# Ordering of the shift and score matmuls on the exp PSUM banks in the first attention pass

A Trainium2 kernel in raw Bass, reviewed for correctness before it was run.

## The reference

~~~python
import numpy as np
import jax
import jax.numpy as jnp
def _softmax(x, axis=-1):
    return jax.nn.softmax(x, axis=axis)
def _gelu(x):
    return jax.nn.gelu(x, approximate=True)
def _silu(x):
    return jax.nn.silu(x)
def _sigmoid(x):
    return jax.nn.sigmoid(x)
def _layernorm(x, axis=-1, eps=1e-05):
    m = jnp.mean(x, axis=axis, keepdims=True)
    v = jnp.var(x, axis=axis, keepdims=True)
    return (x - m) / jnp.sqrt(v + eps)
def _scatter_add(tgt, idx, src, axis=0):
    return tgt.at[idx].add(src)
def _segment_sum(src, seg, n):
    return jax.ops.segment_sum(src, seg, n)
kernel_name = 'mk_flamingo_gated_d2_seqx_r4_d2bd43'
def setup_inputs(seed: int=0):
    np.random.seed(seed)
    _w = jnp.asarray
    def _rec_inputs():
        import jax
        import jax.numpy as jnp
        _rk = jax.random.key(seed)
        x = -0.0002928 + 1 * jax.random.normal(jax.random.fold_in(_rk, 1), (128, 128, 256), jnp.float32)
        _lenS = 128 - jax.random.randint(jax.random.fold_in(_rk, 7), (128,), 0, max(1, 128 // 4) + 1, jnp.int32)
        _lenS2 = 128 - jax.random.randint(jax.random.fold_in(_rk, 8), (128,), 0, max(1, 128 // 4) + 1, jnp.int32)
        _ctx_1024P = jax.random.normal(jax.random.fold_in(_rk, 11), (128, 16, 256), jnp.float32)
        _ctx_1024c = jax.random.dirichlet(jax.random.fold_in(_rk, 511), 0.3 * jnp.ones((16,), jnp.float32), (128, 128))
        _ctx_1024t = jnp.einsum('bsk,bkd->bsd', _ctx_1024c, _ctx_1024P)
        _ctx_1024t = _ctx_1024t * jax.lax.rsqrt(jnp.mean(jnp.square(_ctx_1024t)) + 1e-12) * 0.953939
        ctx_1024 = -1.39393e-06 + 0.999914 * (_ctx_1024t + 0.3 * jax.random.normal(jax.random.fold_in(_rk, 611), (128, 128, 256), jnp.float32))
        _validS = jnp.arange(128)[None, :] < _lenS[:, None]
        _validS2 = jnp.arange(128)[None, :] < _lenS2[:, None]
        _causal = jnp.tril(jnp.ones((128, 128), dtype=bool))
        mask_BxSxS2_ik1 = jnp.where(jnp.broadcast_to(_validS2[:, None, :], (128, 128, 128)), 1, 0).astype(jnp.int32)
        _g = jax.random.normal(jax.random.fold_in(_rk, 9001), (2, 2), jnp.float32)
        _g = jnp.sign(_g) * jnp.maximum(jnp.abs(_g), 1.0) + (_g == 0) * 1.0
        g_xattn = _g[0]
        g_ffn = _g[1]
        return (x, ctx_1024, mask_BxSxS2_ik1, g_xattn, g_ffn)
    x, ctx_1024, mask_BxSxS2_ik1, g_xattn, g_ffn = _rec_inputs()
    def _L0_xattn_setup():
        import jax, jax.numpy as jnp
        import numpy as np
        HEADS = 16
        key = jax.random.key(seed)
        k1, k2, k3 = jax.random.split(key, 3)
        B, S, D = (2, 512, 256)
        return {'query': jax.random.normal(k1, (B, S, D), dtype=jnp.float32), 'key': jax.random.normal(k2, (B, S, D), dtype=jnp.float32), 'value': jax.random.normal(k3, (B, S, D), dtype=jnp.float32)}
    _L0_xattn_all = _L0_xattn_setup()
    _L0_xattn_in = {k: v for k, v in _L0_xattn_all.items() if k in ()}
    del _L0_xattn_all
    def _L0_ffn_setup():
        import jax, jax.numpy as jnp
        import numpy as np
        FEATURES = 256
        D_IN = 256
        def fp8_gemm_optimized(x, input_scale, kernel, kernel_scale):
            s_in = input_scale[0]
            s_k = kernel_scale[0]
            x_q = (x.astype(jnp.float32) / s_in).astype(jnp.float8_e4m3fn)
            k_q = (kernel.astype(jnp.float32) / s_k).astype(jnp.float8_e4m3fn)
            y = jnp.dot(x_q.astype(jnp.float32), k_q.astype(jnp.float32), preferred_element_type=jnp.float32)
            return y * (s_in * s_k)
        key = jax.random.key(seed)
        kx, kk, kb = jax.random.split(key, 3)
        x = jax.random.normal(kx, (4, 2048, D_IN), dtype=jnp.float32)
        limit = np.sqrt(6.0 / (D_IN + FEATURES)).astype(np.float32)
        kernel = jax.random.uniform(kk, (D_IN, FEATURES), dtype=jnp.float32, minval=-limit, maxval=limit).astype(jnp.bfloat16)
        input_scale = jnp.ones((1,), dtype=jnp.float32)
        kernel_scale = jnp.ones((1,), dtype=jnp.float32)
        bias = jnp.zeros((FEATURES,), dtype=jnp.bfloat16)
        return {'x': x, 'kernel': kernel, 'input_scale': input_scale, 'kernel_scale': kernel_scale, 'bias': bias}
    _L0_ffn_all = _L0_ffn_setup()
    _L0_ffn_in = {k: v for k, v in _L0_ffn_all.items() if k in ('kernel', 'input_scale', 'kernel_scale', 'bias')}
    del _L0_ffn_all
    def _L1_xattn_setup():
        import jax, jax.numpy as jnp
        import numpy as np
        INPUT_DIM = 256
        HEADS = 16
        D_K = INPUT_DIM // HEADS
        B, S = (4, 512)
        key = jax.random.key(seed)
        ks = jax.random.split(key, 12)
        scale = 1.0 / np.sqrt(INPUT_DIM)
        inp = {'q': jax.random.normal(ks[0], (B, S, INPUT_DIM), jnp.float32), 'k': jax.random.normal(ks[1], (B, S, INPUT_DIM), jnp.float32), 'v': jax.random.normal(ks[2], (B, S, INPUT_DIM), jnp.float32), 'mask': jax.random.randint(ks[3], (B, S, S), 0, 2, jnp.int32), 'Wq': jax.random.normal(ks[4], (INPUT_DIM, INPUT_DIM), jnp.float32) * scale, 'bq': jnp.zeros((INPUT_DIM,), jnp.float32), 'Wk': jax.random.normal(ks[5], (INPUT_DIM, INPUT_DIM), jnp.float32) * scale, 'bk': jnp.zeros((INPUT_DIM,), jnp.float32), 'Wv': jax.random.normal(ks[6], (INPUT_DIM, INPUT_DIM), jnp.float32) * scale, 'bv': jnp.zeros((INPUT_DIM,), jnp.float32), 'Wo': jax.random.normal(ks[7], (INPUT_DIM, INPUT_DIM), jnp.float32) * scale, 'bo': jnp.zeros((INPUT_DIM,), jnp.float32)}
        return inp
    _L1_xattn_all = _L1_xattn_setup()
    _L1_xattn_in = {k: v for k, v in _L1_xattn_all.items() if k in ('Wq', 'bq', 'Wk', 'bk', 'Wv', 'bv', 'Wo', 'bo')}
    del _L1_xattn_all
    def _L1_ffn_setup():
        import jax, jax.numpy as jnp
        import numpy as np
        EPS = 1e-05
        THRESHOLD = 0.7
        QMAX = 127.0
        def _fake_quant_act(x):
            scale = jnp.maximum(jnp.max(jnp.abs(x)), 1e-08) / QMAX
            q = jnp.round(jnp.clip(x / scale, -QMAX, QMAX)) * scale
            return x + jax.lax.stop_gradient(q - x)
        def _ternary_quant_weight(w):
            absw = jnp.abs(w)
            delta = THRESHOLD * jnp.mean(absw)
            mask = (absw > delta).astype(w.dtype)
            alpha = jnp.sum(absw * mask) / jnp.maximum(jnp.sum(mask), 1.0)
            wq = alpha * jnp.sign(w) * mask
            return w + jax.lax.stop_gradient(wq - w)
        key = jax.random.key(seed)
        k1, k2 = jax.random.split(key)
        B, S, D_IN, D_OUT = (4, 2048, 256, 256)
        x = jax.random.normal(k1, (B, S, D_IN), dtype=jnp.float32)
        weight = jax.random.normal(k2, (D_OUT, D_IN), dtype=jnp.float32) * np.sqrt(2.0 / D_IN)
        gamma = jnp.ones((D_IN,), dtype=jnp.float32)
        beta = jnp.zeros((D_IN,), dtype=jnp.float32)
        return {'x': x, 'weight': weight, 'gamma': gamma, 'beta': beta}
    _L1_ffn_all = _L1_ffn_setup()
    _L1_ffn_in = {k: v for k, v in _L1_ffn_all.items() if k in ('weight', 'gamma', 'beta')}
    del _L1_ffn_all
    return {'x': x, 'ctx_1024': ctx_1024, 'mask_BxSxS2_ik1': mask_BxSxS2_ik1, 'g_xattn': g_xattn, 'g_ffn': g_ffn, 'L0_ffn_kernel': _L0_ffn_in['kernel'], 'L0_ffn_input_scale': _L0_ffn_in['input_scale'], 'L0_ffn_kernel_scale': _L0_ffn_in['kernel_scale'], 'L0_ffn_bias': _L0_ffn_in['bias'], 'L1_xattn_Wq': _L1_xattn_in['Wq'], 'L1_xattn_bq': _L1_xattn_in['bq'], 'L1_xattn_Wk': _L1_xattn_in['Wk'], 'L1_xattn_bk': _L1_xattn_in['bk'], 'L1_xattn_Wv': _L1_xattn_in['Wv'], 'L1_xattn_bv': _L1_xattn_in['bv'], 'L1_xattn_Wo': _L1_xattn_in['Wo'], 'L1_xattn_bo': _L1_xattn_in['bo'], 'L1_ffn_weight': _L1_ffn_in['weight'], 'L1_ffn_gamma': _L1_ffn_in['gamma'], 'L1_ffn_beta': _L1_ffn_in['beta']}
def reference(x, ctx_1024, mask_BxSxS2_ik1, g_xattn, g_ffn, L0_ffn_kernel, L0_ffn_input_scale, L0_ffn_kernel_scale, L0_ffn_bias, L1_xattn_Wq, L1_xattn_bq, L1_xattn_Wk, L1_xattn_bk, L1_xattn_Wv, L1_xattn_bv, L1_xattn_Wo, L1_xattn_bo, L1_ffn_weight, L1_ffn_gamma, L1_ffn_beta):
    import jax
    import jax.numpy as jnp
    def _L0_xattn_ref(query, key, value):
        import jax, jax.numpy as jnp
        import numpy as np
        HEADS = 16
        B, S, D = query.shape
        H = HEADS
        dh = D // H
        q = query.reshape(B, S, H, dh)
        k = key.reshape(B, S, H, dh)
        v = value.reshape(B, S, H, dh)
        scale = 1.0 / jnp.sqrt(jnp.asarray(dh, dtype=query.dtype))
        scores = jnp.einsum('bqhd,bkhd->bhqk', q, k) * scale
        probs = jax.nn.softmax(scores, axis=-1)
        out = jnp.einsum('bhqk,bkhd->bqhd', probs, v)
        return out.reshape(B, S, D)
    def _L0_ffn_ref(x, kernel, input_scale, kernel_scale, bias):
        import jax, jax.numpy as jnp
        import numpy as np
        FEATURES = 256
        D_IN = 256
        def fp8_gemm_optimized(x, input_scale, kernel, kernel_scale):
            s_in = input_scale[0]
            s_k = kernel_scale[0]
            x_q = (x.astype(jnp.float32) / s_in).astype(jnp.float8_e4m3fn)
            k_q = (kernel.astype(jnp.float32) / s_k).astype(jnp.float8_e4m3fn)
            y = jnp.dot(x_q.astype(jnp.float32), k_q.astype(jnp.float32), preferred_element_type=jnp.float32)
            return y * (s_in * s_k)
        dtype = jnp.bfloat16
        x = x.astype(dtype)
        orig_shape = x.shape
        x2 = x.reshape(-1, x.shape[-1])
        y = fp8_gemm_optimized(x2, input_scale, kernel, kernel_scale)
        y = y.astype(dtype) + bias
        return y.reshape(orig_shape[:-1] + (FEATURES,))
    def _L1_xattn_ref(q, k, v, mask, Wq, bq, Wk, bk, Wv, bv, Wo, bo):
        import jax, jax.numpy as jnp
        import numpy as np
        INPUT_DIM = 256
        HEADS = 16
        D_K = INPUT_DIM // HEADS
        B, S = (4, 512)
        bs = q.shape[0]
        def proj(x, W, b):
            return (x @ W.T + b).reshape(bs, -1, HEADS, D_K).transpose(0, 2, 1, 3)
        qh, kh, vh = (proj(q, Wq, bq), proj(k, Wk, bk), proj(v, Wv, bv))
        scores = jnp.einsum('bhqd,bhkd->bhqk', qh, kh) / jnp.sqrt(jnp.float32(D_K))
        scores = jnp.where(mask[:, None] == 0, jnp.float32(-1000000000.0), scores)
        attn = jax.nn.softmax(scores, axis=-1)
        ctx = jnp.einsum('bhqk,bhkd->bhqd', attn, vh)
        concat = ctx.transpose(0, 2, 1, 3).reshape(bs, -1, INPUT_DIM)
        return concat @ Wo.T + bo
    def _L1_ffn_ref(x, weight, gamma, beta):
        import jax, jax.numpy as jnp
        import numpy as np
        EPS = 1e-05
        THRESHOLD = 0.7
        QMAX = 127.0
        def _fake_quant_act(x):
            scale = jnp.maximum(jnp.max(jnp.abs(x)), 1e-08) / QMAX
            q = jnp.round(jnp.clip(x / scale, -QMAX, QMAX)) * scale
            return x + jax.lax.stop_gradient(q - x)
        def _ternary_quant_weight(w):
            absw = jnp.abs(w)
            delta = THRESHOLD * jnp.mean(absw)
            mask = (absw > delta).astype(w.dtype)
            alpha = jnp.sum(absw * mask) / jnp.maximum(jnp.sum(mask), 1.0)
            wq = alpha * jnp.sign(w) * mask
            return w + jax.lax.stop_gradient(wq - w)
        mu = jnp.mean(x, axis=-1, keepdims=True)
        var = jnp.mean(jnp.square(x - mu), axis=-1, keepdims=True)
        xn = (x - mu) * jax.lax.rsqrt(var + EPS) * gamma + beta
        xq = _fake_quant_act(xn)
        wq = _ternary_quant_weight(weight)
        return jnp.einsum('bsi,oi->bso', xq, wq)
    x = x + jnp.tanh(g_xattn[0]) * _L0_xattn_ref(_layernorm(x, axis=-1), ctx_1024, ctx_1024)
    x = x + jnp.tanh(g_ffn[0]) * _L0_ffn_ref(_layernorm(x, axis=-1), L0_ffn_kernel, L0_ffn_input_scale, L0_ffn_kernel_scale, L0_ffn_bias)
    x = x + jnp.tanh(g_xattn[1]) * _L1_xattn_ref(_layernorm(x, axis=-1), ctx_1024, ctx_1024, mask_BxSxS2_ik1, L1_xattn_Wq, L1_xattn_bq, L1_xattn_Wk, L1_xattn_bk, L1_xattn_Wv, L1_xattn_bv, L1_xattn_Wo, L1_xattn_bo)
    x = x + jnp.tanh(g_ffn[1]) * _L1_ffn_ref(_layernorm(x, axis=-1), L1_ffn_weight, L1_ffn_gamma, L1_ffn_beta)
    return x
_drawn_inputs = setup_inputs
def setup_inputs(seed=0):
    import zlib
    import numpy as np
    out = dict(_drawn_inputs(seed))
    spreads = {'g_ffn': (-1.0, 0.2),
     'L0_ffn_bias': (0.0, 0.1),
     'L1_xattn_bq': (0.0, 0.515),
     'L1_xattn_bk': (0.0, 0.8),
     'L1_xattn_bv': (0.0, 0.1),
     'L1_xattn_bo': (0.0, 0.1),
     'L1_ffn_gamma': (1.0, 0.2),
     'L1_ffn_beta': (0.0, 0.1)}
    factors = {}
    for name, (base, spread) in spreads.items():
        noise = np.random.default_rng([zlib.crc32(name.encode()), seed]).standard_normal(out[name].shape)
        drawn = base * np.exp(spread * noise) if base else spread * noise
        out[name] = jnp.asarray(drawn.astype(out[name].dtype))
    for name, factor in factors.items():
        out[name] = (out[name] * factor).astype(out[name].dtype)
    return out
~~~

## The kernel before

This version failed with a data race:

~~~text
PsumBankConflict: PSUM bank conflict (core 0): PE WRITE(bank_exp) and the earlier PE WRITE(bank_exp) both use PSUM bank 2, partitions 0-31, and nothing orders them: the earlier instruction is PE instruction #83 and engine PE is only synchronized with PE instructions through #74. PSUM collision: two Tensor Engine matmuls from different row tiles (stationary operands at SBUF partitions 0 and 64, tiling mode 32x128) write the same PSUM bank quadrant (partitions 0-127 and 0-127) without ordering. The PE array runs different row tiles of one tiling mode concurrently; on trn2 this is NRT error 1004 (PSUM_COLLISION) at 4 or more fp32 columns per matmul and silently wrong sums at 1-2 columns. Order the two with a semaphore wait, or put them on different banks. (neuron-cc's scheduler fences such pairs, in a pass concourse does not run; Tile serializes the accesses to each PSUM bank.)
Prior Instruction I-17976 :  PE Matmult out=[dt.float32@bank_exp_set+256:[[1024, 128], [1, 256]]] in=[dt.float32@UM0_set+256:[[1024, 32], [1, 256]], dt.float32@U0_set+384:[[512, 32], [1, 128]]] start_tensor_calc=False stop_tensor_calc=True tile_size=(32, 128) tile_position=(0, 0) 
Current Instruction I-17988 :  PE Matmult wait:S[a_masked]>=4 out=[dt.float32@bank_exp_set:[[1024, 128], [1, 512]]] in=[dt.bfloat16@sh_T1_set+40960:[[640, 32], [1, 512]], dt.bfloat16@ones_b_set+8192:[[128, 32], [1, 128]]] start_tensor_calc=True stop_tensor_calc=False tile_size=(32, 128) tile_position=(64, 0) 
~~~

Parts that the change does not touch are left out, as marked.

~~~python
from contextlib import ExitStack
import concourse.bass as bass
from concourse import mybir
FP32 = mybir.dt.float32
BF16 = mybir.dt.bfloat16
I32 = mybir.dt.int32
U32 = mybir.dt.uint32
ALU = mybir.AluOpType
ACT = mybir.ActivationFunctionType
AX = mybir.AxisListType
P = 128
D = 256
H = 16
DH = D // H
G = 4
HG = H // G
DC = D // P
VW = DH + 1
RING = 4
UNROLL = 2 * RING
EPS = 1e-5
SCALE = float(DH) ** -0.5
MASKED = -float(2 ** 100)
ROUND = 1.5 * 2.0 ** 23
# ... lines 25 to 29 left out
EXPONENT = 0x7F800000
QMAX = 127.0
THRESHOLD = 0.7
def build(nc, x, ctx, mask, g_xattn, g_ffn, f8_kernel, in_scale, kernel_scale, f8_bias,
          wq, bq, wk, bk, wv, bv, wo, bo, w_tern, gamma, beta, out):
    NB = x.shape[0]
# ... lines 36 to 42 left out
    with stack:
        def sb(name, shape, dt):
            return stack.enter_context(nc.sbuf_tensor(name, shape, dt))
        def ps(name, shape, dt):
            return stack.enter_context(nc.psum_tensor(name, shape, dt))
        def sem(name):
            return stack.enter_context(nc.semaphore(name))
        X = sb("X", [P, NB * D], FP32)
# ... lines 51 to 70 left out
        U = [sb(f"U{n}", [P, 4, P], FP32)[:, :, :] for n in range(RING)]
        UM = [sb(f"UM{n}", [P, 4, 2, P], FP32)[:, :, :, :] for n in range(RING)]
# ... lines 73 to 80 left out
        V = [sb(f"V{n}", [P, H, VW], FP32) for n in range(RING)]
# ... lines 82 to 135 left out
        CONSTS = 19
# ... lines 137 to 160 left out
        a_in_out = sem("a_in_out")
        a_masked = sem("a_masked")
        a_v_made = sem("a_v_made")
        a_max_scores = sem("a_max_scores")
# ... lines 165 to 168 left out
        a_scores = sem("a_scores")
        a_probs_made = sem("a_probs_made")
        a_attn_made = sem("a_attn_made")
        a_attn_out = sem("a_attn_out")
# ... lines 173 to 229 left out
        A_LO, A_HI = -7, NB + 9
        A_ALONE = NB - 1
        AB = A_ALONE + 7
        B_ALONE = A_HI - AB
        B_LO, B_HI = -7, NB + 8
# ... lines 235 to 275 left out
        def _(sp):
# ... lines 277 to 304 left out
            def step_b(i, k, live):
                if live(4):
                    if i < 0:
                        sp.wait_ge(a_v_made, NB + i + 1)
                        sp.wait_ge(*ctx_T_landed(NB + i))
                    else:
                        sp.wait_ge(b_v_proj, i + 1)
                    sp.dma_start(a_ctx[k % RING], out_d[:, i + 4, :]).then_inc(ctx_in[k % RING], 16)
# ... lines 313 to 328 left out
        def _(pool):
# ... lines 330 to 355 left out
            def step_a(i, k, live):
                odd = k % 2 == 1
                if odd and (live(3) or live(-5)):
                    s = k // 2 % 2
                    lo, hi = 0 if live(-5) else 2, 4 if live(3) else 2
                    pool.wait_ge(a_stats, a_stats_by(i - 1))
                    mine(nc.gpsimd.tensor_tensor(a_var[:, lo:hi], a_stat[:, s, lo:hi, 1],
# ... lines 363 to 371 left out
                if live(1):
# ... lines 373 to 376 left out
                    nc.gpsimd.tensor_scalar(UM[s][:, :, 1, :], U[s][:, :, :], heads_eo[:, 1:2], 0.0,
                                            ALU.mult, ALU.add).then_inc(a_masked, 1)
                if live(-3):
                    pool.wait_ge(a_attn_normed, i - 2)
# ... lines 381 to 390 left out
            def step_b(i, k, live):
                odd = k % 2 == 1
                s = k // 2 % 2
                if odd and (live(5) or live(-7)):
                    lo, hi = 0 if live(-7) else 2, 4 if live(5) else 2
                    pool.wait_ge(b_stats, b_stats_by(i - 1))
                    mine(nc.gpsimd.tensor_tensor(a_var[:, lo:hi], a_stat[:, s, lo:hi, 1],
# ... lines 398 to 439 left out
        def _(act):
# ... lines 441 to 457 left out
            def step_a(i, k, live):
                odd = k % 2 == 1
                if odd and live(2):
                    normed(a_xn[1], i + 2, (k // 2 + 1) % 2, 3).then_inc(a_xn_made, 1)
                if not odd and live(-5):
                    normed(ff_xy[:, 1, :], i - 5, (k + 7) // 2 % 2, 1).then_inc(a_fx_made, 1)
                if live(-2):
                    act.wait_ge(a_scores, 2 * (i - 2) + 1)
                    exp_of(1).then_inc(a_probs_made, 1)
                if live(-3):
                    act.wait_ge(a_attn_made, i - 2)
# ... lines 469 to 484 left out
                if live(-2):
                    act.wait_ge(a_scores, 2 * (i - 2) + 2)
                    exp_of(0).then_inc(a_probs_made, 1)
                if odd and (live(3) or live(-5)):
                    act.wait_ge(a_norm, (i + 3) // 2 + 1)
                if odd and live(-5):
                    if live(-7):
                        act.wait_ge(a_ff_scaled, (i - 7) // 2 + 1)
                    normed(ff_xy[:, 0, :], i - 5, k // 2 % 2, 0)
                if not odd and live(2):
                    normed(a_xn[0], i + 2, (k // 2 + 1) % 2, 2).then_inc(a_xn_made, 1)
                if not odd and live(-8):
                    act.wait_ge(a_fq_Td, (i - 8) // 2 + 1)
                    nc.scalar.activation(ff_qT2[:, :, :].rearrange("p c t -> p (c t)"), bank_tb[1][:, 4 * P:8 * P],
                                         ACT.Copy, scale=F8_UP).then_inc(a_fq_out, 1)
            def exp_seed(ring):
                return nc.scalar.activation(exp_pair[:, :, :, :].rearrange("p i h t -> p (i h) t"),
                                            mask_T[ring].rearrange("p (o t) -> p o t", o=1).broadcast_to([P, H // 2, P]),
                                            ACT.Copy)
            def step_b(i, k, live):
                odd = k % 2 == 1
                if live(5) and not live(4):
                    act.wait_ge(b_primed, 1)
                if live(-2):
# ... lines 509 to 514 left out
                if live(-2):
                    act.wait_ge(b_probs_made, 2 * (i - 2) + 1)
                    exp_seed(k % 2).then_inc(b_exp_seeded, 1)
                if not odd and live(4):
                    act.wait_ge(b_n1_made, (i + 4) // 2 + 1)
                    for n in range(2):
# ... lines 521 to 540 left out
                if live(-1):
                    if live(-2):
                        act.wait_ge(b_probs_made, 2 * (i - 2) + 2)
                    else:
                        act.wait_ge(b_shift_out, i)
                    exp_seed((k + 1) % 2).then_inc(b_exp_seeded, 1)
# ... lines 547 to 570 left out
        def _(vec):
# ... lines 572 to 576 left out
            def settle(n=None):
                vec.wait_ge(vec_own, own[0] if n is None else n)
            v = nc.vector
            a_stats_done, b_stats_done = [0], [0]
# ... lines 581 to 657 left out
            vec.wait_ge(gates_made, 1)
            vec.wait_ge(bv_out, 1)
            mine(v.tensor_tensor(bo_bc[:, :], max_pair[:, 0, 0:2, :].rearrange("p h t -> p (h t)"), bo_bc[:, :], ALU.add))
            settle()
            mine(v.tensor_scalar(bo_bc[:, :], bo_bc[:, :], gate[:, 1:2], None, ALU.mult))
            settle()
            v.tensor_tensor(alpha[:, :], alpha[:, :], gate[:, 3:4], ALU.mult).then_inc(setup_done, 1)
            bank_oh = bank_o[:, :].rearrange("p (h c) -> p h c", h=H)
            def attn_scaled():
                return v.tensor_tensor(attn[:, :].rearrange("p (h d) -> p h d", d=DH), bank_oh[:, :, 0:DH],
                                       rden[:, :].rearrange("p (h o) -> p h o", o=1).broadcast_to([P, H, DH]),
                                       ALU.mult)
            def max_of(n, k2):
                return v.tensor_reduce(a_nmax[:, k2, n * H // 2:(n + 1) * H // 2],
                                       max_pair[:, :, :, :].rearrange("p i h t -> p (i h) t"), axis=AX.X,
                                       op=ALU.max, negate=True)
            def step_a(i, k, live):
                odd = k % 2 == 1
                s, n = (k + 1) // 2 % 2, (k + 1) % 2
                y = a_y[(k + 6) // 2 % 2]
                if live(0):
                    vec.wait_ge(a_max_scores, 2 * i + 1)
                    max_of(0, k % 2).then_inc(a_max_made, 1)
                if live(5):
                    vec.wait_ge(*x_landed(i + 5))
                    n_bn = a_stat_of(v.bn_stats(st6[:, :], xs(i + 5)))
                if odd and (live(5) or live(-3)) and (live(1) or live(-7)) and not live(0):
                    vec.wait_ge(a_stats_got, (i + 1) // 2 + 1)
                if live(5):
                    vec.wait_ge(a_stats, n_bn)
                    a_stat_of(v.bn_aggr(a_stat[:, s, 2 + n, :], st6[:, :]))
                if odd and live(-7):
                    vec.wait_ge(a_fx_made, (i - 7) // 2 + 1)
                    v.tensor_scalar(a_t, ff_xy[:, :, :].rearrange("p b n -> p (b n)"), scales[:, 2:3],
                                    None, ALU.mult).then_inc(a_ff_scaled, 1)
                if not odd and live(-8):
                    if live(-10) and not live(0):
                        vec.wait_ge(a_fq_Td, (i - 10) // 2 + 1)
                    vec.wait_ge(a_grid_added, (i - 8) // 2 + 1)
                    v.tensor_tensor(ff_qq[:, :, :].rearrange("p b n -> p (b n)"), a_t, a_e, ALU.subtract)\
                     .then_inc(a_fq_made, 1)
                if live(-3):
                    vec.wait_ge(a_attn_back, i - 2)
                    mine(v.reciprocal(rden[:, :], bank_oh[:, :, DH]))
                    settle()
                    attn_scaled().then_inc(a_attn_normed, 1)
                if live(0):
                    vec.wait_ge(a_max_scores, 2 * i + 2)
                    max_of(1, k % 2).then_inc(a_max_made, 1)
                if odd and live(-7):
                    vec.wait_ge(a_ff_scaled, (i - 7) // 2 + 1)
                    n_e = mine(v.tensor_scalar(a_e.bitcast(U32), a_t.bitcast(U32), EXPONENT, None, ALU.bitwise_and))
                if not odd and live(-10):
                    vec.wait_ge(a_y_out, (i - 10) // 2 + 1)
                    n_y = mine(v.tensor_tensor(y, y, f8_bias_bc[:, :].rearrange("p (b n) -> p b n", b=1)
                                               .broadcast_to([P, 2, D]), ALU.add))
                if live(-3):
                    vec.wait_ge(a_x_added, i - 2)
                    n_bn = a_stat_of(v.bn_stats(st6f[:, :], xs(i - 3)))
                if odd and live(-7):
                    settle(n_e)
                    v.tensor_scalar(a_e, a_e, F8_LEAST, F8_ROUND, ALU.max, ALU.mult).then_inc(a_grid_made, 1)
                if not odd and live(-10):
                    settle(n_y)
                    v.scalar_tensor_tensor(xs2(i - 10), y.rearrange("p b n -> p (b n)"), gate[:, 2:3],
                                           xs2(i - 10), ALU.mult, ALU.add).then_inc(a_y_used, 1)
                if live(-3):
                    vec.wait_ge(a_stats, n_bn)
                    a_stat_of(v.bn_aggr(a_stat[:, s, n, :], st6f[:, :]))
            def max_seed(ring):
                return v.tensor_copy(max_pair[:, :, :, :].rearrange("p i h t -> p (i h) t"),
                                     mask_b[ring].rearrange("p (o t) -> p o t", o=1).broadcast_to([P, H // 2, P]))
            def step_b(i, k, live):
                odd = k % 2 == 1
                s, n = (k + 1) // 2 % 2, (k + 1) % 2
                if live(5) and not live(4):
                    vec.wait_ge(b_primed, 1)
                if live(-4):
                    vec.wait_ge(b_y_made, i - 3)
                    v.scalar_tensor_tensor(xs(i - 4), bank_m[:, D:2 * D], gate[:, 1:2], xs(i - 4),
                                           ALU.mult, ALU.add).then_inc(b_y_added, 1)
                if live(-5):
                    vec.wait_ge(b_y_added, i - 4)
                    n_f = b_stat_of(v.bn_stats(st6_b[n][:, 6:12], xs(i - 5)))
                if live(7):
                    n_bn = b_stat_of(v.bn_stats(st6_b[n][:, 0:6], xs(i + 7)))
                if live(0):
                    vec.wait_ge(b_max_scores, 2 * i + 1)
                    n_max = mine(max_of(0, k % 2))
                    settle(n_max)
                    max_seed(k % RING).then_inc(b_max_seeded, 1)
                if live(-3):
                    vec.wait_ge(b_attn_back, i - 2)
                    mine(v.reciprocal(rden[:, :], bank_oh[:, :, DH]))
                    settle()
                    attn_scaled().then_inc(b_attn_normed, 1)
                if live(1):
                    vec.wait_ge(*mask_landed(i + 1))
                    v.tensor_scalar(mask_b[(k + 1) % RING], mask_i[(k + 1) % 2], 0.0, MASKED,
                                    ALU.is_equal, ALU.mult).then_inc(b_mask_made, 1)
                def biased(pair, part):
                    return v.tensor_tensor(pair.rearrange("p c b t -> p c (b t)"),
                                           bank_t[0][:, :].rearrange("p (c n) -> p c n", c=DC),
                                           bqk_T[:, part * DC:(part + 1) * DC].rearrange("p (c o) -> p c o", o=1)
                                           .broadcast_to([P, DC, 2 * P]), ALU.add)
                if odd and live(1) or not odd and live(2):
                    vec.wait_ge(b_qk_proj, i + 3)
                    (biased(k_pair[(k + 1) // 2 % RING], 1) if odd else biased(q_pair[(k + 2) // 2 % 2], 0))\
                        .then_inc(b_qk_made, 1)
                if odd and (live(7) or live(-5)) and (live(3) or live(-9)) and not live(0):
                    vec.wait_ge(b_stats_got, (i + 3) // 2 + 1)
                if live(-5):
                    vec.wait_ge(b_stats, n_f)
                    b_stat_of(v.bn_aggr(a_stat[:, s, n, :], st6_b[n][:, 6:12]))
                if live(7):
                    vec.wait_ge(b_stats, n_bn)
                    b_stat_of(v.bn_aggr(a_stat[:, s, 2 + n, :], st6_b[n][:, 0:6]))
                if live(-8):
                    vec.wait_ge(b_n2_scaled, i - 7)
                    v.tensor_reduce(col(absmax, i - 8), n2[(k + 1) % 2], axis=AX.X, op=ALU.max,
                                    apply_absolute_value=True).then_inc(b_n2_used, 1)
                if live(0):
                    vec.wait_ge(b_max_scores, 2 * i + 2)
                    max_of(1, k % 2).then_inc(b_max_made, 1)
                if live(1):
                    vec.wait_ge(b_mask_made, i + 2)
                    if live(0):
                        vec.wait_ge(b_max_made, i + 1)
                    max_seed((k + 1) % RING).then_inc(b_max_seeded, 1)
            both_passes(step_a, step_b, edge)
            vec.wait_ge(b_n2_used, NB)
            v.tensor_reduce(nmax[:, 0:1], absmax[:, :], axis=AX.X, op=ALU.max).then_inc(scale_in, 1)
            vec.wait_ge(scale_all, 1)
            mine(v.tensor_scalar(nmax[:, 2:3], nmax[:, 1:2], 1e-8, 1.0 / QMAX, ALU.max, ALU.mult))
            settle()
            mine(v.reciprocal(nmax[:, 3:4], nmax[:, 2:3]))
            mine(v.tensor_tensor(nmax[:, 4:5], nmax[:, 2:3], alpha[:, :], ALU.mult))
            settle()
            mine(v.tensor_scalar(rstd4[:, :], rstd4[:, :], nmax[:, 3:4], None, ALU.mult))
            mine(v.tensor_scalar(shift4[:, :], shift4[:, :], nmax[:, 3:4], None, ALU.mult))
            mine(v.tensor_scalar(gb_T[:, 1, :], gb_T[:, 1, :], nmax[:, 3:4], None, ALU.mult))
            settle()
            vec.drain().then_inc(pass_end, 1)
            vec.wait_ge(pass_end, 5)
            def step_c(i, k, live):
                if live(0):
                    vec.wait_ge(c_out, i + 1)
                    v.tensor_scalar(c_qT[k].rearrange("p c b t -> p (c b t)"), c_f[k].rearrange("p c b t -> p (c b t)"),
                                    ROUND, ROUND, ALU.add, ALU.subtract).then_inc(c_q_made, 1)
                if live(-1):
                    vec.wait_ge(c_y_made, i)
                    v.scalar_tensor_tensor(xs2(2 * i - 2), bank_y[(k + 3) % RING],
                                           nmax[:, 4:5], xs2(2 * i - 2), ALU.mult, ALU.add).then_inc(c_x_done, 1)
                if live(3):
                    v.tensor_scalar(c_x[(k + 3) % RING][:, D:2 * D], xs(2 * i + 7), col(rstd4, 2 * i + 7),
                                    col(shift4, 2 * i + 7), ALU.mult, ALU.add).then_inc(c_normed_v, 1)
            steps_c(step_c, -3, NB // 2 + 1)
        @block.tensor
        def _(pe):
            pe.wait_ge(ident_made, 2)
            pe.wait_ge(weights_in, 16 * 5)
            mm = nc.tensor.matmul
            def weight_T(n):
                w = X[:, (NB - 10 + 2 * n) * D:(NB - 8 + 2 * n) * D]
                for ic in range(DC):
                    for oc in range(DC):
                        last = nc.tensor.transpose(
                            bank_t[n % 2][:, (ic * DC + oc) * P:(ic * DC + oc + 1) * P],
                            w[:, oc * D + ic * P:oc * D + (ic + 1) * P], identf[:, :])
                last.then_inc(set_w_T, 1)
            for n in range(4):
                if n >= 2:
                    pe.wait_ge(set_w_out, n - 1)
                weight_T(n)
            pe.wait_ge(tern_sum, 1)
            mm(bank_m[:, 0:1], ones, nmax[:, 0:1], start=True, stop=True).then_inc(tern_tot, 1)
            pe.wait_ge(tern_sum, 2)
            mm(bank_m[:, 1:3], ones, nmax[:, 3:5], start=True, stop=True).then_inc(tern_tot, 1)
            pe.wait_ge(set_w_out, 4)
            weight_T(4)
            pe.wait_ge(bv_made, 1)
            for c in range(DC):
                last = mm(max_pair[:, 0, 0:2, :].rearrange("p h t -> p (h t)"), bv_cols[:, c, :], woT[:, c, :],
                          start=c == 0, stop=c == DC - 1)
            last.then_inc(bv_out, 1)
            pe.wait_ge(setup_done, 1)
            def attn_transposes():
                for g in range(G):
                    last = nc.tensor.transpose(bank_o[:, g * P:(g + 1) * P], attn_T[:, g, :], identf[:, :])
                return last
            def add_shift(n, ring, start):
                for r in (2 * (1 - n), 2 * (1 - n) + 1):
                    last = mm(exp_pair[:, r % 2, :, :], ones_b[32 * r:32 * r + 32, :],
                              sh_T[ring][32 * r:32 * r + 32, :], start=start, stop=False, skip_group_check=True)
                return last
            def max_mm(r, c, now, start):
                return mm(max_pair[:, r % 2, 2 * c:2 * c + 2, :], now[0][32 * r:32 * r + 32, c, :],
                          now[1][32 * r:32 * r + 32, c, :, :], start=start, stop=True, skip_group_check=True)
            def exp_mm(r, c, before):
                return mm(exp_pair[:, r % 2, 2 * c:2 * c + 2, :], before[0][32 * r:32 * r + 32, c, :],
                          before[1][32 * r:32 * r + 32, c, :, :], start=False, stop=True, skip_group_check=True)
            def weigh(k4, n, c, j):
                r, e = 2 * n + j // 2, j % 2
                return mm(bank_o[32 * j:32 * j + VW, (2 * c + n) * P:(2 * c + n + 1) * P],
                          V[k4][:, 8 * c + 2 * r + e, :], a_probs[n][:, r % 2 * HG + 2 * c + e, :],
                          start=True, stop=True)
            def fill_a(i, n, k, live):
                now = (U[k % RING][:, 0:DC], UM[k % RING][:, DC:2 * DC])
                before = (U[(k + 2) % RING][:, DC:2 * DC], UM[(k + 2) % RING][:, 0:DC])
                lo, hi = 2 * n, 2 * (1 - n)
                if live(-2):
                    if n == 1:
                        pe.wait_ge(a_probs_made, 2 * (i - 2) + 1)
                    elif live(0):
                        pe.wait_ge(a_masked, i + 1)
                    add_shift(n, k % 2, True)
                elif live(0):
                    pe.wait_ge(a_masked, i + 1)
                for c in range(DC):
                    if live(0):
                        if c == 0 and n + 2 * i > 0:
                            pe.wait_ge(a_max_made, 2 * i + n)
                        max_mm(lo, c, now, True)
                        last = max_mm(lo + 1, c, now, True)
                        if c == DC - 1:
                            last.then_inc(a_max_scores, 1)
                    if live(-2):
                        exp_mm(hi, c, before)
                        last = exp_mm(hi + 1, c, before)
                        if c == DC - 1:
                            last.then_inc(a_scores, 1)
            def step_a(i, k, live):
                odd = k % 2 == 1
                fill_a(i, 0, k, live)
                if live(-3):
                    pe.wait_ge(a_probs_made, 2 * (i - 3) + 2)
                    for c in range(DC):
                        for j in range(HG):
                            last = weigh((k + 1) % RING, 0, c, j)
                    last.then_inc(a_attn_made, 1)
                if live(1):
                    s = (k + 1) % RING
                    pe.wait_ge(a_xn_made, i + 2)
                    for n in range(DC):
                        nc.tensor.transpose(bank_t[0][:, n * P:(n + 1) * P], a_xn[(k + 1) % 2][:, n * P:(n + 1) * P],
                                            identf[:, :])
                    pe.wait_ge(*ctx_landed(i + 1, 0))
                    for n in range(DC):
                        last = nc.tensor.transpose(bank_t[0][:, (DC + n) * P:(DC + n + 1) * P],
                                                   a_ctx[s][:, n * P:(n + 1) * P], identf[:, :])
                    last.then_inc(a_in_Td, 1)
                if live(-1):
                    pe.wait_ge(a_shift_made, i)
                    for b in range(4):
                        last = nc.tensor.transpose(bank_tb[1][:, b * P:(b + 1) * P], sh[:, b * P:(b + 1) * P],
                                                   ident[:, :])
                    last.then_inc(a_shift_Td, 1)
                if odd and live(-9):
                    pe.wait_ge(a_fq_out, (i - 9) // 2 + 1)
                    for b in range(2):
                        for c in range(DC):
                            last = mm(bank_m[:, b * D:(b + 1) * D], ff_qT2[:, DC * b + c, :], f8_w[:, c, :],
                                      start=c == 0, stop=c == DC - 1)
                    last.then_inc(a_fy_made, 1)
                if live(-3):
                    pe.wait_ge(a_attn_out, i - 2)
                    attn_transposes().then_inc(a_attn_back, 1)
                fill_a(i, 1, k, live)
                if live(-2):
                    if live(-3):
                        pe.wait_ge(a_attn_normed, i - 2)
                    if not live(0):
                        pe.wait_ge(a_v_made, i - 1)
                if live(-1) and not live(-2):
                    pe.wait_ge(a_shift_out, i)
                if live(-2):
                    for c in range(DC):
                        for j in range(HG):
                            if live(-1) and c == 0 and j == 1:
                                pe.wait_ge(a_shift_out, i)
                            weigh((k + 2) % RING, 1, c, j)
                if not odd and live(-8):
                    pe.wait_ge(a_fq_made, (i - 8) // 2 + 1)
                    for n in range(2 * DC):
                        last = nc.tensor.transpose(bank_tb[1][:, (4 + n) * P:(5 + n) * P],
                                                   ff_qq[:, n // DC, n % DC * P:(n % DC + 1) * P], ident[:, :])
                    last.then_inc(a_fq_Td, 1)
            def fill_b(i, n, k, live):
                now = (qT[k % RING], k_eo[k % 2])
                before = (kT[(k + 6) % UNROLL], q_eo[(k + 2) % RING])
                lo, hi = 2 * n, 2 * (1 - n)
                for c in range(DC):
                    if live(0):
                        if c == 0:
                            pe.wait_ge(b_max_seeded, 2 * i + n + 1)
                        max_mm(lo, c, now, False)
                        last = max_mm(lo + 1, c, now, False)
                        if c == DC - 1:
                            last.then_inc(b_max_scores, 1)
                    if live(-2):
                        if c == 0:
                            pe.wait_ge(b_exp_seeded, 2 * (i - 2) + n + 1)
                        exp_mm(hi, c, before)
                        exp_mm(hi + 1, c, before)
                if live(-2):
                    add_shift(n, k % 2, False).then_inc(b_scores, 1)
            def step_b(i, k, live):
                odd = k % 2 == 1
                if live(5) and not live(4):
                    for b in bank_max + bank_exp:
                        last = mm(b, ident[:, :], ident[:, :].rearrange("p (o t) -> p o t", o=1)
                                  .broadcast_to([P, HG, P]), start=True, stop=True, skip_group_check=True)
                    last.then_inc(b_primed, 1)
                if live(0) and not live(-3):
                    pe.wait_ge(b_masked, i + 1)
                fill_b(i, 0, k, live)
                if live(-3):
                    pe.wait_ge(b_attn_out, i - 2)
                    attn_transposes().then_inc(b_attn_back, 1)
                if live(-1):
                    pe.wait_ge(b_shift_made, i)
                    for b in range(4):
                        if odd and live(1) and b >= 2:
                            pe.wait_ge(*ctx_landed(i + b - 1, 1))
                        nc.tensor.transpose(bank_tb[1][:, b * P:(b + 1) * P], sh[:, b * P:(b + 1) * P], ident[:, :])
                    nc.tensor.transpose(bank_tb[1][:, 4 * P:5 * P], mask_b[(k + 3) % RING], ident[:, :])\
                      .then_inc(b_shift_Td, 1)
                elif odd and live(1):
                    for b in range(2, 4):
                        pe.wait_ge(*ctx_landed(i + b - 1, 1))
                if live(3):
                    pe.wait_ge(b_in_out, i + 4)
                def project_pair(w, src):
                    for n in range(DC):
                        for c in range(DC):
                            last = mm(bank_t[0][:, n * D:(n + 1) * D].rearrange("p (b t) -> p b t", b=2),
                                      w[:, c, n * P:(n + 1) * P], src(c), start=c == 0, stop=c == DC - 1)
                    last.then_inc(b_qk_proj, 1)
                if odd and live(1):
                    project_pair(wkT, lambda c: ctx_pair[(k + 1) // 2 % 2][:, :, c, :])
                elif not odd and live(2):
                    project_pair(wqT, lambda c: xn_T[:, c, :, :])
                if live(-4):
                    pe.wait_ge(b_y_added, i - 3)
                if live(1) and not live(-2) and (k + AB) % 2 == 1:
                    pe.wait_ge(a_y_out, (i + AB - 9) // 2 + 1)
                if live(1):
                    for c in range(DC):
                        last = mm(bank_m[:, 0:D], ctx_T[(k + 1) % RING][:, c, :], wvT[:, c, :],
                                  start=c == 0, stop=c == DC - 1)
                    last.then_inc(b_v_proj, 1)
                fill_b(i, 1, k, live)
                if live(-1) and not live(-2):
                    pe.wait_ge(b_shift_out, i)
                if live(-2):
                    if live(-3):
                        pe.wait_ge(b_attn_normed, i - 2)
                    for c in range(DC):
                        for j in range(HG):
                            if live(-1) and c == 0 and j == 1:
                                pe.wait_ge(b_shift_out, i)
                            if live(4) and c == 0 and j == 2:
                                pe.wait_ge(b_xn_made, i + 5)
                            weigh((k + 2) % RING, 1, c, j)
                if live(-3):
                    if not live(-2):
                        pe.wait_ge(b_attn_normed, i - 2)
                    for c in range(DC):
                        last = nc.tensor.transpose(bank_t[1][:, D + c * P:D + (c + 1) * P], attn[:, c * P:(c + 1) * P],
                                                   identf[:, :])
                    last.then_inc(b_cn_Td, 1)
                if odd and live(1) or not odd and live(2):
                    pe.wait_ge(b_qk_made, i + 3)
                if live(4):
                    if not live(-2):
                        pe.wait_ge(b_xn_made, i + 5)
                    for c in range(DC):
                        last = nc.tensor.transpose(bank_t[0][:, c * P:(c + 1) * P], a_xn[k % 2][:, c * P:(c + 1) * P],
                                                   identf[:, :])
                    last.then_inc(b_in_Td, 1)
                if live(-2):
                    for c in range(DC):
                        for j in range(HG):
                            if c == 0 and j == 0:
                                pe.wait_ge(b_probs_made, 2 * (i - 2) + 2)
                            if live(1) and c == 0 and j == 1:
                                pe.wait_ge(b_v_out, i + 2)
                            if live(1) and c == 0 and j == 2:
                                pe.wait_ge(b_masked, i + 2)
                            last = weigh((k + 2) % RING, 0, c, j)
                    last.then_inc(b_attn_made, 1)
                elif live(1):
                    pe.wait_ge(b_v_out, i + 2)
                if live(-3):
                    pe.wait_ge(b_cn_out, i - 2)
                    for c in range(DC):
                        last = mm(bank_m[:, D:2 * D], cn_nT[:, c, :], woT[:, c, :], start=c == 0, stop=c == DC - 1)
                    last.then_inc(b_y_made, 1)
            both_passes(step_a, step_b)
            pe.drain().then_inc(pass_end, 1)
            pe.wait_ge(pass_end, 5)
            def step_c(i, k, live):
                if live(2):
                    s = (k + 2) % RING
                    pe.wait_ge(c_normed, i + 3)
                    for n in range(2 * DC):
                        if n == DC:
                            pe.wait_ge(c_normed_v, i + 3)
                        last = nc.tensor.transpose(bank_x[s][:, n * P:(n + 1) * P], c_x[s][:, n * P:(n + 1) * P],
                                                   identf[:, :])
                    last.then_inc(c_Td, 1)
                if live(0):
                    pe.wait_ge(c_q_made, i + 1)
                    y = bank_y[k % RING]
                    for n in range(2 * DC):
                        last = mm(y[:, n // DC * D:(n // DC + 1) * D], c_qT[k][:, n % DC, n // DC, :],
                                  tern[:, n % DC, :], start=n % DC == 0, stop=n % DC == DC - 1)
                    last.then_inc(c_y_made, 1)
            steps_c(step_c, -2, NB // 2)
INPUTS = ['x', 'ctx_1024', 'mask_BxSxS2_ik1', 'g_xattn', 'g_ffn', 'L0_ffn_kernel', 'L0_ffn_input_scale',
          'L0_ffn_kernel_scale', 'L0_ffn_bias', 'L1_xattn_Wq', 'L1_xattn_bq', 'L1_xattn_Wk', 'L1_xattn_bk',
          'L1_xattn_Wv', 'L1_xattn_bv', 'L1_xattn_Wo', 'L1_xattn_bo', 'L1_ffn_weight', 'L1_ffn_gamma',
          'L1_ffn_beta']
def kernel(**inputs):
    import numpy as np
    import concourse.bacc as bacc
# ... lines 1084 to 1086 left out
    for name in INPUTS:
        a = np.ascontiguousarray(inputs[name])
        arrays[f"in_{name}"] = a
        args.append(nc.dram_tensor(f"in_{name}", a.shape, mybir.dt.from_np(a.dtype), kind="ExternalInput").ap())
    shape = arrays["in_x"].shape
    args.append(nc.dram_tensor("out_y", shape, FP32, kind="ExternalOutput").ap())
# ... lines 1093 to 1096 left out
~~~

## The change

The change orders the first half's shift matmuls in the first pass behind the exponentials that still read the same two PSUM banks. The `a_probs_made` wait that stood in front of the delayed `weigh(..., 0, ...)` moves up to the first `add_shift`. The `a_masked` wait moves onto the second shift matmul, ahead of the max-score matmuls that need the masked operand. The later wait stays only for the last step, where no fill precedes it.

~~~diff
--- before.py
+++ after.py
@@ -844,10 +844,12 @@
             def attn_transposes():
                 for g in range(G):
                     last = nc.tensor.transpose(bank_o[:, g * P:(g + 1) * P], attn_T[:, g, :], identf[:, :])
                 return last
-            def add_shift(n, ring, start):
+            def add_shift(n, ring, start, masked=0):
                 for r in (2 * (1 - n), 2 * (1 - n) + 1):
+                    if r == 3 and masked:
+                        pe.wait_ge(a_masked, masked)
                     last = mm(exp_pair[:, r % 2, :, :], ones_b[32 * r:32 * r + 32, :],
                               sh_T[ring][32 * r:32 * r + 32, :], start=start, stop=False, skip_group_check=True)
                 return last
             def max_mm(r, c, now, start):
@@ -867,11 +869,11 @@
                 lo, hi = 2 * n, 2 * (1 - n)
                 if live(-2):
                     if n == 1:
                         pe.wait_ge(a_probs_made, 2 * (i - 2) + 1)
-                    elif live(0):
-                        pe.wait_ge(a_masked, i + 1)
-                    add_shift(n, k % 2, True)
+                    elif live(-3):
+                        pe.wait_ge(a_probs_made, 2 * (i - 3) + 2)
+                    add_shift(n, k % 2, True, i + 1 if live(0) and n == 0 else 0)
                 elif live(0):
                     pe.wait_ge(a_masked, i + 1)
                 for c in range(DC):
                     if live(0):
@@ -889,9 +891,10 @@
             def step_a(i, k, live):
                 odd = k % 2 == 1
                 fill_a(i, 0, k, live)
                 if live(-3):
-                    pe.wait_ge(a_probs_made, 2 * (i - 3) + 2)
+                    if not live(-2):
+                        pe.wait_ge(a_probs_made, 2 * (i - 3) + 2)
                     for c in range(DC):
                         for j in range(HG):
                             last = weigh((k + 1) % RING, 0, c, j)
                     last.then_inc(a_attn_made, 1)
~~~

## The check

The check is the build for the chip, then a run in the instruction-level simulator with its race detector on. The run must end, and the outputs must be finite and agree with the reference within bounds. The ways it can end:

A. it passes
B. a data race: two accesses to the same memory (SBUF, PSUM or DRAM) that nothing orders, a PSUM bank conflict among them
C. a semaphore race: a wait that different increments can meet, or an increment or clear that is not ordered with a wait and can change what the wait sees
D. deadlock or hang: instructions wait on each other for ever, whether the build finds the cycle, the simulator stops, or the run times out
E. NaN or inf turns up in an output or on the way
F. wrong values: finite, but they differ from the reference by more than the check allows
G. a read of memory that was never written or still holds another tile's data, or an access out of bounds
H. the build refuses the kernel: no space, an operand or instruction that the hardware rules do not allow, or a check of the builder such as low-precision accumulation
I. the chip stops the program with an error

## The review, before the run

**The reported conflict.** The earlier write is `exp_mm(0, 1, before)` in `fill_a(2, 1)`. Counting PE instructions from setup gives 24 before the passes, 74 before that fill, and this matmul as #83. The later one is `add_shift(0, ...)` with r = 2 at i = 3. The new `elif live(-3): pe.wait_ge(a_probs_made, 2 * (i - 3) + 2)` requires 2 there. ACT makes that second increment with `exp_of(0)`, after waiting for `a_scores` 2, which #84 raises. #83 and the bank's reader are therefore ordered before r = 2, and bank 1 (r = 3) is covered too.

**Other half, pass a.** For n = 1, the wait for `2 * (i - 2) + 1` puts `exp_of(1)` before r = 0, 1. For n = 0 at i = 2 there is no earlier exponential, so no wait is needed. Safe.

**`a_masked`.** For n = 0 the loop visits r = 2, 3, so the wait is always emitted, before the first `max_mm`. The r = 2 matmul reads only `ones_b` and `sh_T`. `sh_T` was awaited through `a_shift_out` one step earlier. Calls from `fill_b` keep `masked=0`. Safe.

**Delayed weigh.** With `live(-2)` and `live(-3)` the fill has already waited for the same value. At i = NB + 2 the explicit wait remains. Safe.

**Max banks.** `a_max_made` at 2i + n orders each change of row tile. In pass b, `b_max_seeded` and `b_exp_seeded` count 2i + n + 1 and 2(i - 2) + n + 1. Both match the seeds issued. Safe.

**Deadlock.** The awaited exponential sits in ACT step i - 1, and its scores come from `fill_a(i - 1, 1)`, which PE has already issued. The visible code shows no cycle. ACT lines 469-484 are hidden.

**SBUF, shapes and numerics.** `a_probs[0]` is rewritten only after `a_attn_made`, and `a_probs[1]` only after a later `a_scores`. Operands and accumulation flags are unchanged.

**Hand-over between the passes (least trust).** AB = NB - 1 + 7 = 134, so b step -5 is paired with a step 129. Step a runs first in a pair. At b = -1, PE waits for `a_y_out` 63, whose matmul belongs to a step 133, so the opposite order would block.

At b = -5 PE runs `for b in bank_max + bank_exp: last = mm(b, ident...)`, which overwrites both exp banks. In a step 129, `live(-2)` still holds for item 127, so `fill_a(129, 1)` has just written its r = 0, 1 scores. ACT must read them with `exp_of(0)`, which raises `a_probs_made` to 256.

The PE waits on that path include:
- `a_probs_made` 254 at the start of the step, from the new line.
- `a_probs_made` 255 before the second half.
- `a_attn_normed` 127, which concerns item 126. It comes through `a_attn_out`, which ACT should raise before this `exp_of(0)`.
- `a_v_made` 128, which concerns V of item 127.
- No `a_shift_out` wait, because item 128 is not live.

None of these reaches 256. The first wait for 256 is in a step 130, after the priming matmuls. `b_primed` holds ACT and VectorE back from seeding, but does not hold PE back from priming.

In pass b, `weigh(..., 0, ...)` runs at the end of the same step behind `2 * (i - 2) + 2`. A wait of that kind at the end of a step 129 would have protected the priming. Here the weigh belongs to the next step. The PE block is shown whole, so only the hidden `both_passes` could add an order.

The PSUM page of the Trainium skill says that a TensorE write and a ScalarE read on one bank and quadrant collide without arbitration. An order-based detector should report PE's priming write against ACT's read of `bank_exp`. The max banks are safer: PE waited for `a_shift_made` 128 at step 128, and the shift for item 127 should follow its last maximum.

**Chances.** A 15%, B 74%, C 2%, D 4%, E 1%, F 2%, G 1%, H 1%, I 0%.

Forecast: B

## The result

The version failed with a data race.

~~~text
PsumBankConflict: PSUM bank conflict (core 0): PE WRITE(bank_t1) and the earlier Activation READ(bank_t1) both use PSUM bank 5, partitions 0-31, and nothing orders them: the earlier instruction is Activation instruction #60 and engine PE is only synchronized with Activation instructions through #59. Two engines may not access one 2048-byte PSUM bank within the same 32-partition quadrant at the same time, reads included and whether or not their bytes overlap (here partitions 0-127 on Activation and 0-127 on PE): the bank is one single-ported RAM per partition and the hardware does not arbitrate. On trn2 the NEFF runs to completion and NRT reports TRAINIUM_NC_ERROR_TYPE_PSUM_COLLISION (NRT_EXEC_COMPLETED_WITH_ERR, code 1004), a colliding read can return corrupted data and a colliding Activation or DVE write is mostly dropped; measured for every pairing of a PE write, an Activation read or write and a DVE read or write in one block, clean across quadrants and across banks. Order the two with a semaphore wait, or put them on different banks. (neuron-cc's scheduler fences such pairs, in a pass concourse does not run; Tile serializes the accesses to each PSUM bank.)
Prior Instruction I-5791 : ACT Activation wait:S[a_fq_Td]>=1 out=[dt.bfloat16@ff_qT2_set:[[512, 128], [1, 512]]] in=[dt.bfloat16@bank_t1_set+512:[[1024, 128], [1, 512]], 0, 747690747629015200000000000000000000, 0] func=ActivationFunctionType.Copy  update:S[a_fq_out]++1
Current Instruction I-18374 :  PE Matmult wait:S[a_shift_made]>=9 out=[dt.bfloat16@bank_t1_set:[[1024, 128], [1, 128]]] in=[dt.bfloat16@ident_set:[[128, 128], [1, 128]], dt.bfloat16@sh_set:[[512, 128], [1, 128]]] start_tensor_calc=True stop_tensor_calc=True is_transpose=True tile_size=(128, 128) tile_position=(0, 0) 
~~~

## The repair

A later version passed the same check. Against the failing version:

~~~diff
--- before.py
+++ after.py
@@ -900,23 +900,27 @@
                     last.then_inc(a_attn_made, 1)
                 if live(1):
                     s = (k + 1) % RING
                     pe.wait_ge(a_xn_made, i + 2)
                     for n in range(DC):
                         nc.tensor.transpose(bank_t[0][:, n * P:(n + 1) * P], a_xn[(k + 1) % 2][:, n * P:(n + 1) * P],
                                             identf[:, :])
                     pe.wait_ge(*ctx_landed(i + 1, 0))
                     for n in range(DC):
+                        if n == 1 and odd and live(-9):
+                            pe.wait_ge(a_fq_out, (i - 9) // 2 + 1)
                         last = nc.tensor.transpose(bank_t[0][:, (DC + n) * P:(DC + n + 1) * P],
                                                    a_ctx[s][:, n * P:(n + 1) * P], identf[:, :])
                     last.then_inc(a_in_Td, 1)
                 if live(-1):
                     pe.wait_ge(a_shift_made, i)
+                    if odd and live(-9) and not live(1):
+                        pe.wait_ge(a_fq_out, (i - 9) // 2 + 1)
                     for b in range(4):
                         last = nc.tensor.transpose(bank_tb[1][:, b * P:(b + 1) * P], sh[:, b * P:(b + 1) * P],
                                                    ident[:, :])
                     last.then_inc(a_shift_Td, 1)
                 if odd and live(-9):
                     pe.wait_ge(a_fq_out, (i - 9) // 2 + 1)
                     for b in range(2):
                         for c in range(DC):
                             last = mm(bank_m[:, b * D:(b + 1) * D], ff_qT2[:, DC * b + c, :], f8_w[:, c, :],
@@ -961,18 +965,19 @@
                         if c == 0:
                             pe.wait_ge(b_exp_seeded, 2 * (i - 2) + n + 1)
                         exp_mm(hi, c, before)
                         exp_mm(hi + 1, c, before)
                 if live(-2):
                     add_shift(n, k % 2, False).then_inc(b_scores, 1)
             def step_b(i, k, live):
                 odd = k % 2 == 1
                 if live(5) and not live(4):
+                    pe.wait_ge(a_probs_made, 2 * NB)
                     for b in bank_max + bank_exp:
                         last = mm(b, ident[:, :], ident[:, :].rearrange("p (o t) -> p o t", o=1)
                                   .broadcast_to([P, HG, P]), start=True, stop=True, skip_group_check=True)
                     last.then_inc(b_primed, 1)
                 if live(0) and not live(-3):
                     pe.wait_ge(b_masked, i + 1)
                 fill_b(i, 0, k, live)
                 if live(-3):
                     pe.wait_ge(b_attn_out, i - 2)
~~~

## Which parts matter

Each of these was run through the same check:

- only the part of the repair at lines 909 to 909 (from `last = nc.tensor.transpose(bank_t[0][:, (DC + n) * P:(DC + n + 1) * P]`) of the failing version: failed with a data race, as before
- only the part of the repair at lines 914 to 914 (from `for b in range(4):`) of the failing version: failed with a data race, as before
- only the part of the repair at lines 970 to 970 (from `for b in bank_max + bank_exp:`) of the failing version: failed with a data race, as before
- the repair without its part at lines 909 to 909 (from `last = nc.tensor.transpose(bank_t[0][:, (DC + n) * P:(DC + n + 1) * P]`) of the failing version: failed with a data race, as before
- the repair without its part at lines 914 to 914 (from `for b in range(4):`) of the failing version: failed with a data race, as before
- the repair without its part at lines 970 to 970 (from `for b in bank_max + bank_exp:`) of the failing version: failed with a data race ("PsumBankConflict: PSUM bank conflict (core 0): Activation READ(bank_exp) and the earlier PE WRITE(bank_exp) both use PSUM bank 2, partitions 0-31, and nothing orders them: the earlier instruction is PE instruction #6647 and engine Activation is only synchronized with PE instructions through #6636. Two engines may not access one 2048-byte PSUM bank within the same 32-partition quadrant at the same time, reads included and whether or not their bytes overlap (here partitions 0-127 on PE and 0-127 on Activation): the bank is one single-ported RAM per partiti")

## Why

**The fault.** Two uses share one PSUM bank in the first pass.

At the end of an even step, ACT reads its upper half: `bank_tb[1][:, 4 * P:8 * P]` into `ff_qT2`, ending in `.then_inc(a_fq_out, 1)`. In the next step, PE writes its lower half with the transposes of `sh` into `bank_tb[1][:, b * P:(b + 1) * P]`. PE's only wait for that read, `pe.wait_ge(a_fq_out, (i - 9) // 2 + 1)`, stands after those transposes. There it covers the matmuls that use `ff_qT2`, but not these transposes.

**The trip.** The read carries `a_fq_Td` >= 1. With `(i - 8) // 2 + 1` = 1 at an even step, that is step 8. The write carries `a_shift_made` >= 9, and `pe.wait_ge(a_shift_made, i)` makes that step 9.

At step 9, PE has waited for:
- `a_probs_made` 14, raised by `exp_of(0)` of ACT's step 8.
- `a_xn_made` 11, which counts items from 0, so it is item 10. It is raised by the `normed(a_xn[0], i + 2, ...)` of ACT's step 8.

That `normed` stands directly before the read. This fits "only synchronized with Activation instructions through #59" with the read as #60. The columns do not overlap (0–127 against 512–1023), but the bank is the same.

**The change.** It did not bring this fault in. The moved `a_probs_made` wait keeps its value and stood ahead of these transposes before too. By the code, the order was missing in the earlier version as well, which stopped at step 3 on `bank_exp`. The new run got past that conflict.

**The repair.** Line 909 puts the `a_fq_out` wait inside the ctx transposes, which write `bank_t[0]`, so it precedes the shift transposes. Step 9 then needs `a_fq_out` 1, which is the read's own increment. This is a real order, not a silenced check.

Line 914 does the same where `live(1)` is false. With NB = 128 and `live(n)` read as 0 <= i + n < NB, that is step 127 alone.

Line 970 concerns another fault: the priming of `bank_max + bank_exp` ahead of ACT's last `exp_of(0)`. Without it the run fails on `bank_exp`, with PE at #6647 and ACT synchronized through #6636. If `bank_max` holds two banks, the gap of 11 is eight `weigh` matmuls, two max primings and the first exp priming.

Removing any one part fails and no part passes alone, so all three are needed. By the code, line 909 cures the printed message, and 914 and 970 cure conflicts at later steps.

**Not settled.** Apart from the run without line 970, the partial runs are shown only as "as before", so which access pair each one reported is not shown. What raises `a_shift_made` is in lines left out. The tool's message shows only that it does not cover the read.

## On a chip

Yes, if the two accesses overlap in time: the PSUM page of the Trainium skill reports that a TensorE write and a ScalarE read of one bank and quadrant raise the collision error even at disjoint columns, and that the colliding read mostly returns wrong data, which here would go into `ff_qT2`. Whether they overlap on a given run depends on timing that nothing shown measures.

## The review in hindsight

The letter was right, but the place named was not the one that failed first. The hand-over race it described is real: the run without the wait at line 970 fails on `bank_exp`, as argued in "The first wait for 256 is in a step 130, after the priming matmuls."

The miss is one of coverage. For PSUM the review closed only the exp and max banks, then wrote "**Hand-over between the passes (least trust).**" `bank_tb[1]` is never mentioned, so nothing in the review checks its order.

The PE block and the visible part of ACT's `step_a` were enough to suspect it, though what raises `a_shift_made` is hidden, so they could not settle it. ACT's last instruction of an even step reads `bank_tb[1][:, 4 * P:8 * P]`. PE's next step writes `bank_tb[1][:, b * P:(b + 1) * P]`, and `pe.wait_ge(a_fq_out, (i - 9) // 2 + 1)` appears only below that write. Listing PE's waits at step 9, as the review did for step 129, gives `a_xn_made` 11 as the latest point in ACT that the visible code shows PE to have reached, one instruction short.

## What to carry to other kernels

A race detector that stops at the first conflict says nothing about later ones, so after such a fix every PSUM bank needs the same trace, not only the bank in the message. Keep the books by whole bank: two column halves used by different engines on the same partitions still need an order. Check that the wait for a read stands before the next write to that bank, not merely before the use of the data read out, and check the tail steps separately, where a condition such as `live(1)` removes the place that holds the wait.
